# A change to a kernel

A Trainium2 kernel in Tile. Each change is traced through the code before it is run; then its result is given, and at the end why.

## The inputs

The reference program's inputs, by name, type and shape:

~~~text
L0_attn_x: float32 [1, 2048, 128]
L0_attn_Wq: float32 [128, 128]
L0_attn_bq: float32 [128]
L0_attn_Wk: float32 [128, 128]
L0_attn_bk: float32 [128]
L0_attn_Wv: float32 [128, 128]
L0_attn_bv: float32 [128]
L0_attn_Wo: float32 [128, 128]
L0_attn_bo: float32 [128]
L0_ffn_router_w: float32 [16, 128]
L0_ffn_gate_up_proj: float32 [16, 128, 256]
L0_ffn_down_proj: float32 [16, 128, 128]
L0_ffn_shared_gate_w: float32 [512, 128]
L0_ffn_shared_up_w: float32 [512, 128]
L0_ffn_shared_down_w: float32 [128, 512]
L0_c: float32 [1, 128]
L0_wmod: float32 [128, 768]
L1_attn_Wk: float32 [128, 16]
L1_attn_Wv: float32 [128, 16]
L1_attn_Wq: float32 [8, 128, 16]
L1_attn_Wp: float32 [128, 128]
L1_attn_bp: float32 [128]
L1_ffn_W_r: float32 [128, 128]
L1_ffn_W_k: float32 [128, 128]
L1_ffn_W_v: float32 [128, 128]
L1_ffn_mu_r: float32 [128]
L1_ffn_mu_k: float32 [128]
L1_c: float32 [1, 128]
L1_wmod: float32 [128, 768]
~~~

## The kernel

This version passes the check below. Parts that the changes do not touch are left out, as marked.

~~~python
import math
from contextlib import ExitStack
import concourse.bass as bass
import concourse.tile as tile
from concourse import mybir
from concourse.ap import dram_disjoint_views
from concourse.masks import make_identity
from concourse._compat import with_exitstack
F32 = mybir.dt.float32
F32R = mybir.dt.float32r
I32 = mybir.dt.int32
U32 = mybir.dt.uint32
AF = mybir.ActivationFunctionType
ALU = mybir.AluOpType
AX = mybir.AxisListType
PSUM = bass.MemoryType.PSUM
P = 128
T = 2048
NT = T // P
QB = 512
NB = T // QB
TB = QB // P
H0, D0 = 16, 8
H1, D1 = 8, 16
NE = 16
# ... lines 26 to 31 stand in the diff
RT = 64
VW = 9
MASKED = -2.0 ** 100
LOWEST = -3.0e38
V_BQ, V_BK, V_BO, V_C0, V_C1, V_BP, V_MUR, V_MUK, NV = 0, 1, 2, 3, 4, 5, 6, 7, 8
@with_exitstack
def two_layers(ctx: ExitStack, tc: tile.TileContext, a: dict, out: bass.AP):
    nc = tc.nc
    const = ctx.enter_context(tc.tile_pool(name="const", bufs=1))
    ident = const.tile([P, P], F32, name="ident")
    make_identity(nc, ident)
    eps = const.tile([P, 1], F32, name="eps")
    nc.gpsimd.memset(eps, 1e-5)
    def load(name, shape, eng, src=None):
        t = const.tile(shape, F32, name=name + "_sb", tag=name)
        eng.dma_start(out=t, in_=a[name] if src is None else src)
        return t
    x = const.tile([P, NT, P], F32, name="x")
    xv = a["x"].rearrange("(t p) c -> p t c", p=P)
    def load_x(b, eng):
        eng.dma_start(out=x[:, b * TB:(b + 1) * TB, :], in_=xv[:, b * TB:(b + 1) * TB, :])
    load_x(0, nc.sync)
    vec = load("vec", [P, NV], nc.scalar)
    load_x(1, nc.scalar)
    wmod = [load("wmod0", [P, 6 * P], nc.sync)]
    load_x(2, nc.sync)
# ... lines 58 to 63 stand in the diff
    wo0 = load("wo0", [P, P], nc.sync)
    wr0 = load("wr0", [P, NE], nc.sync)
    wsg = load("wsg", [P, NS * P], nc.sync)
    wsu = load("wsu", [P, NS * P], nc.sync)
    wsd = load("wsd", [P, NS, P], nc.sync)
    wk1 = load("wk1", [P, P], nc.sync)
    wv1 = load("wv1", [P, W], nc.sync)
    wq1 = load("wq1", [P, P], nc.sync)
    wq1s = load("wq1s", [P, 4, P], nc.sync)
    wo1 = load("wo1", [P, P], nc.sync)
    wfr = load("wfr", [P, P], nc.sync)
    wfk = load("wfk", [P, P], nc.sync)
    wfv = load("wfv", [P, P], nc.sync)
    def vcol(i, n=1):
        return vec[:, i:i + n]
    last_rows = const.tile([P, 1], F32, name="last_rows")
    nc.vector.tensor_reduce(last_rows, ident[:, 31::32], AX.X, ALU.add)
    mods = []
    sg = const.tile([P, 2], F32, name="sg")
    sc = const.tile([P, 2], F32, name="sc")
    def modulation(layer, ps):
        if layer == 0:
            nc.scalar.activation(sg, vcol(V_C0, 2), AF.Sigmoid)
            nc.vector.tensor_mul(sc, sg, vcol(V_C0, 2))
        for j in range(6):
            nc.tensor.matmul(ps[:, j:j + 1], wmod[layer][:, j * P:(j + 1) * P],
                             sc[:, layer:layer + 1], start=True, stop=True)
        m = const.tile([P, 6], F32, name=f"mod{layer}", tag=f"mod{layer}")
        nc.vector.tensor_copy(m, ps[:, :6])
        for j in (1, 4):
            nc.vector.tensor_scalar_add(m[:, j:j + 1], m[:, j:j + 1], 1.0)
        mods.append(m)
    def gates(layer):
        for j in (2, 5):
            g = mods[layer][:, j:j + 1]
            sign = const.tile([P, 1], F32, name=f"sign{layer}{j}", tag=f"sign{layer}{j}")
            nc.vector.tensor_scalar(sign, g, 0.0, 2.0, ALU.is_ge, ALU.mult)
            nc.vector.tensor_scalar_add(sign, sign, -1.0)
            mag = const.tile([P, 1], F32, name=f"mag{layer}{j}", tag=f"mag{layer}{j}")
            nc.vector.scalar_tensor_tensor(mag, g, -1.0, g, ALU.mult, ALU.max)
            nc.vector.tensor_scalar_max(mag, mag, 0.25)
            nc.vector.tensor_mul(g, sign, mag)
    later = const.tile([P, QB], F32, name="later")
    nc.gpsimd.memset(later, 0.0)
    nc.gpsimd.affine_select(out=later, in_=later, compare_op=ALU.is_ge, fill=MASKED,
                            base=QB - P, pattern=[[-1, QB]], channel_multiplier=1)
    low = const.tile([P, 2, 2], F32, name="low")
    for i, at in enumerate((ident.rearrange("p (r c) -> p r c", c=4)[:, :, 2:4],
# ... lines 112 to 117 stand in the diff
    nc.gpsimd.memset(blank, 0.0)
    iota = const.tile([P, 32], F32, name="iota")
    nc.gpsimd.iota(iota, pattern=[[P, 32]], base=0, channel_multiplier=0,
                   allow_small_or_imprecise_dtypes=True)
    at = [const.tile([P, NE], F32, name=f"at{b}") for b in range(NB + 1)]
    nc.gpsimd.iota(at[0], pattern=[[T, NE]], base=0, channel_multiplier=0,
                   allow_small_or_imprecise_dtypes=True)
    earlier = const.tile([P, NE, NE], F32, name="earlier")
    nc.gpsimd.memset(earlier, float(P))
    nc.gpsimd.affine_select(out=earlier, in_=earlier, compare_op=ALU.is_gt, fill=0.0,
                            base=0, pattern=[[1, NE], [-1, NE]], channel_multiplier=0)
    ones_f = const.tile([P, P], F32, name="ones_f")
    nc.gpsimd.memset(ones_f, 1.0)
    ones_r = const.tile([P, P], F32R, name="ones_r")
    nc.scalar.copy(ones_r, ones_f)
    nc.gpsimd.affine_select(out=ones_f, in_=ones_f, compare_op=ALU.is_gt, fill=0.0,
                            base=0, pattern=[[1, P]], channel_multiplier=-1)
    before_r = const.tile([P, P], F32R, name="before_r")
    nc.scalar.copy(before_r, ones_f)
    rank = const.tile([P, NE], F32, name="rank")
    for e in range(NE):
        nc.gpsimd.memset(rank[:, e:e + 1], float(NE - e))
    def layernorm_T(hT, off, scale, shift, tagp):
        with tc.tile_pool(name=tagp + "_s", bufs=1) as one, \
                tc.tile_pool(name=tagp + "_w", bufs=4) as wp, \
                tc.tile_pool(name=tagp + "_p", bufs=4, space=PSUM) as pp:
# ... lines 144 to 151 left out
            for b in range(NB):
                ps = pp.tile([P, QB], F32, name=f"{tagp}ps{b}", tag="ps")
                for i in range(TB):
                    t = b * TB + i
                    xn = wp.tile([P, P], F32, name=f"{tagp}xn{t}", tag="xn")
                    nc.vector.tensor_scalar(xn, x[:, t, :], mv[:, t, 0:1], rstd[:, t:t + 1],
                                            ALU.subtract, ALU.mult)
                    nc.tensor.transpose(ps[:, i * P:(i + 1) * P], xn, ident)
                nc.scalar.activation(hT[:, off + b * QB:off + (b + 1) * QB], ps, AF.Identity,
                                     bias=shift, scale=scale)
    lnp = ctx.enter_context(tc.tile_pool(name="lnp", bufs=2))
# ... lines 163 to 182 left out
    def normal(b, name, mv, rstd):
        xn = lnp.tile([P, TB, P], F32, name=name + "xn", tag="xn")
# ... lines 185 to 188 left out
    def turn_normal(ps, xn, dst, scale, shift):
        for i in range(TB):
            nc.tensor.transpose(ps[:, i * P:(i + 1) * P], xn[:, i, :], ident)
        nc.scalar.activation(dst, ps, AF.Identity, bias=shift, scale=scale)
    def add_to_x(b, t, ps):
        for i in range(TB):
            nc.tensor.transpose(ps[:, i * P:(i + 1) * P], t[:, i * P:(i + 1) * P], ident)
        xb = x[:, b * TB:(b + 1) * TB, :]
        nc.vector.tensor_tensor(xb, xb, ps.rearrange("p (t c) -> p t c", c=P), ALU.add)
    def split(ps, bias, hi, lo):
        if bias is None:
            nc.scalar.copy(hi, ps)
            nc.vector.tensor_tensor(lo, ps, hi.bitcast(F32), ALU.subtract)
        else:
            nc.scalar.activation(hi, ps, AF.Identity, bias=bias)
            nc.vector.scalar_tensor_tensor(lo, ps, bias, hi.bitcast(F32), ALU.add, ALU.subtract)
    def pair_rows(pool, name, nst):
        t = pool.tile([P, nst], F32, name=name)
        for k in range(nst):
            at = ident.rearrange("p (g w) -> p g w", w=RT)[:, :, 2 * k:2 * k + 2]
            nc.vector.tensor_reduce(t[:, k:k + 1], at, AX.XY, ALU.add)
        return t
    def stack(dst, halves, order, queues, step=4):
        for c in range(4):
            eng = queues[c % len(queues)]
            eng.dma_start(out=dst[c::step].bitcast(F32), in_=halves[order[c]].bitcast(F32))
    def stacked(ps, wS, h, side, tmp, dst):
        nc.tensor.matmul(ps, wS, h, start=True, stop=True)
        nc.scalar.activation(tmp, ps, AF.Copy, scale=low[:, side, 1:2])
        nc.vector.scalar_tensor_tensor(dst, ps, low[:, side, 0:1], tmp.bitcast(F32),
                                       ALU.mult, ALU.add)
    def fold_gate(pool, ps, wo, bo, ga, name):
# ... lines 221 to 223 left out
        for i, v in enumerate((ga, bg)):
            nc.tensor.matmul(ps[:, i * P:(i + 1) * P], v.to_broadcast([P, P]), ident,
                             start=True, stop=True)
        nc.vector.tensor_tensor(wog, wo, ps[:, :P], ALU.mult)
        rows = pool.tile([P, P], F32, name=name + "bgrows")
        nc.scalar.copy(rows, ps[:, P:2 * P])
        return wog, rows
    def add_rows(b, rows):
        xb = x[:, b * TB:(b + 1) * TB, :]
        nc.gpsimd.tensor_tensor(xb, xb, rows.unsqueeze(1).to_broadcast([P, TB, P]), ALU.add)
    def attention(layer, hT, ngrp, dk, scale, causal, kvp, begin, prepare, wq, bq, folded, ended,
                  last, spare=()):
        L = f"a{layer}"
        step = RT // dk
        fused = step > 4
        lag = int(causal)
        S = P // RT
        nst = HG // S
        nrow = S * dk
        with ExitStack() as s:
            qp = s.enter_context(tc.tile_pool(name=L + "q", bufs=2))
            ep = s.enter_context(tc.tile_pool(name=L + "e", bufs=5 + lag))
            op = s.enter_context(tc.tile_pool(name=L + "o", bufs=2))
            ps_s = s.enter_context(tc.tile_pool(name=L + "ps", bufs=3, space=PSUM))
            ps_v = s.enter_context(tc.tile_pool(name=L + "pv", bufs=1, space=PSUM))
            banks = [ps_v.tile([P, QB], F32, name=f"{L}bank{i}", tag=f"bank{i}") for i in range(2)]
            weighing = -1
            def other_bank():
                return banks[(weighing + 1) % 2]
# ... lines 253 to 259 stand in the diff
                ones = kvp.tile([P, nst, P], F32R, name=L + "ones")
                nc.gpsimd.tensor_copy(ones, ones_rows.unsqueeze(2).to_broadcast([P, nst, P]))
            masked = kvp.tile([P, QB], F32, name=L + "masked") if causal else None
            negmax = []
            for i in range(2):
                t = kvp.tile([P, TB, P], F32, name=f"{L}nm{i}", tag=f"nm{i}")
                nc.gpsimd.memset(t, 0.0)
                negmax.append(t)
            units = [(b, grp) for b in range(NB) for grp in range(ngrp)]
            attended = {}
            def project_q(b):
                if b in qS:
                    return
                ps = other_bank()
                nc.tensor.matmul(ps, wq, hT[:, b * QB:(b + 1) * QB], start=True, stop=True)
                hi = kvp.tile([P, QB], F32R, name=f"{L}qh{b}", tag="qh")
                lo = kvp.tile([P, QB], F32R, name=f"{L}ql{b}", tag="ql")
                split(ps, bq, hi, lo)
                t = stacks[b % 2] if fused else kvp.tile([P, P // dk // S, QB], F32R,
                                                         name=f"{L}qS{b}", tag=f"qS{b % 2}")
                if fused and b == 1:
                    nc.gpsimd.memset(t.bitcast(F32), 0.0)
                for st in range(P // dk // S):
                    if fused and b >= 2:
                        nc.sync.dma_start(out=t[31::32, st, :].bitcast(F32), in_=zeros)
                    rows = slice(st * nrow, (st + 1) * nrow)
                    stack(t[:, st, :], (hi[rows], lo[rows]), (0, 0, 1, 1),
                          (nc.sync,), step)
                qS[b] = t
            def first_pass(u):
                b, grp = units[u]
                pm = qp.tile([P, TB, HG, NB], F32, name=f"{L}mx{u}", tag="mx")
                nkb = b + 1 if causal else NB
                def step(i, kb, pair):
                    own = causal and kb == b
                    n = (i + 1) * P if own else QB
                    ps = ps_s.tile([P, 2, QB], F32, name=f"{L}p1_{u}_{i}_{kb}_{pair}", tag="s")
                    for j in range(2):
                        g = 2 * pair + j
                        st, r = grp * nst + g // S, RT * (g % S)
                        nc.tensor.matmul(ps[:, j, :n], qS[b][r:r + RT, st, i * P:(i + 1) * P],
                                         kS(st)[r:r + RT, kb * QB:kb * QB + n],
                                         start=True, stop=True)
                    if not own:
                        nc.vector.tensor_reduce(pm[:, i, 2 * pair:2 * pair + 2, kb], ps,
                                                AX.X, ALU.max)
                    for j in range(2 if own else 0):
                        g = 2 * pair + j
                        nc.vector.tensor_tensor_reduce(
                            masked[:, :n], ps[:, j, :n], later[:, QB - n:], 1.0, LOWEST,
                            ALU.add, ALU.max, pm[:, i, g, kb:kb + 1])
                def largest():
                    nx = qp.tile([P, TB, HG], F32, name=f"{L}nx{u}", tag="nx")
                    nc.vector.tensor_reduce(nx, pm[:, :, :, :nkb], AX.X, ALU.max, negate=True)
                    nm = negmax[u % 2]
                    if fused:
                        parts = [(nm[:, :, :nm_rows].rearrange("p t (g w) -> p t g w", w=2), nx)]
                    else:
                        parts = [(nm.rearrange("p t (g w) -> p t g w", w=RT)[:, :, :, 2 * k:],
                                  nx[:, :, k * S:(k + 1) * S]) for k in range(nst)]
# ... lines 320 to 322 left out
                def turn():
                    nm = negmax[u % 2]
                    mT = qp.tile([nm_rows, QB], F32R, name=f"{L}mT{u}", tag="mT")
                    ps = other_bank()
                    for i in range(TB):
                        nc.tensor.transpose(ps[:, i * P:(i + 1) * P], nm[:, i, :], ident)
                    nc.scalar.copy(mT, ps[:nm_rows])
                    if fused:
                        for k in range(nst):
                            nc.sync.dma_start(
                                out=qS[b][31::32, grp * nst + k, :].bitcast(F32),
                                in_=mT[2 * S * k:2 * S * (k + 1), :].bitcast(F32))
# ... lines 335 to 340 stand in the diff
                b, grp = units[u]
                nk = TB * (b + 1) if causal else NT
                av = banks[u % 2]
                held = {}
                def first_query(kt):
                    return (kt - TB * b) * P if causal and kt >= TB * b else 0
                def score(kt, pair):
                    own = causal and kt >= TB * b
                    q0 = first_query(kt)
                    ps = ps_s.tile([P, 2, QB], F32, name=f"{L}p2_{u}_{kt}_{pair}", tag="s")
                    for j in range(2):
                        g = 2 * pair + j
                        st, r = grp * nst + g // S, RT * (g % S)
                        nc.tensor.matmul(ps[:, j, q0:], kS(st)[r:r + RT, kt * P:(kt + 1) * P],
                                         qS[b][r:r + RT, st, q0:], start=True, stop=fused)
                    assert u in shift
                    for j in range(0 if fused else 2):
                        g = 2 * pair + j
                        r = RT * (g % S)
                        nc.tensor.matmul(ps[:, j, q0:], ones[r:r + RT, g // S, :],
                                         shift[u][r:r + RT, q0:],
                                         start=False, stop=True)
                    e = ep.tile([P, 2, QB], F32, name=f"{L}e_{u}_{kt}_{pair}", tag="e")
                    nc.scalar.activation(e[:, :, q0:], ps[:, :, q0:], AF.Exp, scale=scale)
                    if own:
                        nc.gpsimd.affine_select(
                            out=e[:, :, q0:q0 + P], in_=e[:, :, q0:q0 + P],
                            compare_op=ALU.is_ge, fill=0.0, base=0,
                            pattern=[[0, 2], [1, P]], channel_multiplier=-1)
                    held[kt, pair] = e
                def weigh(kt, c0, c1):
                    nonlocal weighing
                    weighing = u
                    c0 = max(c0, first_query(kt))
                    for g in range(HG):
                        if c0 < c1:
                            nc.tensor.matmul(av[g * W:(g + 1) * W, c0:c1], vA(kt, grp * HG + g),
                                             held[kt, g // 2][:, g % 2, c0:c1],
                                             start=(kt == 0 and c0 == 0), stop=(kt == nk - 1),
                                             skip_group_check=True)
                def steps():
                    for kt in range(nk):
                        for half in range(2):
                            score(kt, 1 - half)
                            yield
                            if len(weights) > lag:
                                weights.pop(0)()
                        for half in range(2):
                            weights.append(lambda kt=kt, half=half: weigh(
                                kt, half * QB // 2, (half + 1) * QB // 2))
                    last = weights.pop()
                    weights.append(lambda: (last(), late.extend(normalise(u, av))))
                return steps()
            def normalise(u, av):
# ... lines 395 to 397 left out
                    attended[b] = op.tile([P, TB, P // dk, dk], F32, name=f"{L}on{b}", tag="on")
                on = attended[b]
                def divide():
                    ps = other_bank()
                    for i in range(TB):
                        nc.tensor.transpose(ps[:, i * P:(i + 1) * P], o[:, i * P:(i + 1) * P],
                                            ident)
                    pv = ps.rearrange("p (t g w) -> p t g w", t=TB, w=W)
                    r = op.tile([P, TB, HG], F32, name=f"{L}r{u}", tag="r")
                    nc.vector.reciprocal(r, pv[:, :, :, dk])
                    nc.vector.tensor_tensor(
                        on[:, :, grp * HG:(grp + 1) * HG, :], pv[:, :, :, :dk],
                        r.unsqueeze(3).to_broadcast([P, TB, HG, dk]), ALU.mult)
                def turn_back():
                    ps = other_bank()
                    for i in range(TB):
                        nc.tensor.transpose(ps[:, i * P:(i + 1) * P],
                                            on[:, i].rearrange("p h d -> p (h d)"), ident)
                    onT = op.tile([P, QB], F32, name=f"{L}onT{b}", tag="onT")
                    nc.scalar.copy(onT, ps)
                    attended[b] = onT
                def project():
                    ps = other_bank()
                    for i in range(TB):
                        nc.tensor.matmul(ps[:, i * P:(i + 1) * P],
                                         attended[b][:, i * P:(i + 1) * P], folded[0],
                                         start=True, stop=True)
                    xb = x[:, b * TB:(b + 1) * TB, :]
# ... lines 426 to 432 stand in the diff
                for u in range(len(units)):
                    b, grp = units[u]
                    if grp == 0 and b == 0:
                        project_q(0)
                    for i, step in enumerate(first_pass(u)):
                        if fused and (grp, i) == (1, LEAD + 4) and b + 1 < NB:
                            project_q(b + 1)
                        if not fused and (grp, i) == (0, 1) and b + 1 < NB:
                            ready.extend(prepare(b + 1, other_bank))
                            ready.append(lambda b=b: project_q(b + 1))
                        step()
                        if ready:
                            ready.pop(0)()
                        yield
                    while grp == ngrp - 1 and ready:
                        ready.pop(0)()
            ends, total = [], 0
            for b, grp in units:
                total += TB * (b + 1 if causal else NB) * HG // 2
                ends.append(total)
            ahead, at = all_first(), 0
            def look_ahead(upto):
                nonlocal at
                while True:
                    if turns:
                        turns[0][0] += 1
                        if turns[0][0] > 2:
                            turns.pop(0)[1]()
                    if at >= min(upto, total):
                        break
                    next(ahead)
                    at += 1
            look_ahead(ends[0] + LEAD)
            for u in range(len(units)):
                steps = second_pass(u)
                size = ends[u] - (ends[u - 1] if u else 0)
                more = ends[u + 1] - ends[u] if u + 1 < len(units) else 0
                for n in range(1, size + 1):
                    next(steps)
                    look_ahead(ends[u] + LEAD + more * n // size)
                    if n == size:
                        next(steps, None)
                    if n == LEAD and u + 1 == len(units):
                        late.extend(ended(other_bank))
                    if spare and u >= 2 and n % 4 == 2:
                        spare.pop(0)()
                    if late and (n % 2 == 1 or u + 1 == len(units)):
                        late.pop(0)()
            while weights:
                weights.pop(0)()
# ... lines 483 to 495 stand in the diff
                                tag="stats")
                mv = wp.tile([P, TB, nc.vector.BN_AGGR_DIM], F32, name=f"ln0mv{b}", tag="mv")
                for i in range(TB):
                    nc.vector.bn_stats(stats[:, i, :], x[:, b * TB + i, :])
                    nc.vector.bn_aggr(mv[:, i, :], stats[:, i, :])
                rstd = wp.tile([P, TB], F32, name=f"ln0rstd{b}", tag="rstd")
                nc.scalar.activation(rstd, mv[:, :, 1], AF.Sqrt, bias=eps)
                got[b] = mv, rstd
            def end(b):
# ... lines 505 to 514 stand in the diff
                end(b)
    a0 = ctx.enter_context(ExitStack())
    pool = a0.enter_context(tc.tile_pool(name="a0kv", bufs=1))
# ... lines 518 to 540 stand in the diff
                nc.tensor.matmul(ps[:, j, :], wk0, hT[:, b * QB:(b + 1) * QB],
# ... lines 542 to 569 stand in the diff
    row = const.tile([P, NT], F32, name="row")
    row_i = const.tile([P, NT], I32, name="row_i")
    sent = dram_disjoint_views(a["sent"], NT)
    def route(b, bank, parts=False):
        got = []
        cols = slice(HOFF + b * QB, HOFF + (b + 1) * QB)
        ts = slice(b * TB, (b + 1) * TB)
        def choose():
            ps = bank()[:, :TB * NE].rearrange("p (t e) -> p t e", e=NE)
            for i in range(TB):
                lo = HOFF + b * QB + i * P
                nc.tensor.matmul(ps[:, i, :], h1[:, lo:lo + P], wr0, start=True, stop=True)
            nc.vector.tensor_reduce(top[:, ts], ps, AX.X, ALU.max)
            r = lnp.tile([P, TB, NE], F32, name=f"ranked{b}", tag="ranked")
            best = lnp.tile([P, TB], F32, name=f"best{b}", tag="best")
            nc.vector.tensor_tensor(r, ps, top[:, ts].unsqueeze(2).to_broadcast([P, TB, NE]),
                                    ALU.is_equal)
            nc.vector.tensor_tensor(r, r, rank.unsqueeze(1).to_broadcast([P, TB, NE]), ALU.mult)
            nc.vector.tensor_reduce(best, r, AX.X, ALU.max)
            nc.vector.tensor_tensor(mine[:, ts, :], r,
                                    best.unsqueeze(2).to_broadcast([P, TB, NE]), ALU.is_equal)
            nc.scalar.activation(topsig[:, ts], top[:, ts], AF.Tanh, scale=0.5)
            nc.vector.tensor_scalar(topsig[:, ts], topsig[:, ts], 0.5, 0.5, ALU.mult, ALU.add)
        def place(bank=bank):
# ... lines 594 to 596 left out
            for i in range(TB):
                t = b * TB + i
                nc.tensor.matmul(ps[:, i + 1:, :], ones_r,
                                 mine[:, t:t + 1, :].to_broadcast([P, TB - i, NE]),
                                 start=False, stop=(i == TB - 1), skip_group_check=True)
            r = lnp.tile([P, TB, NE], F32, name=f"place{b}", tag="ranked")
            nc.vector.tensor_tensor(r, ps[:, :TB, :],
                                    at[b].unsqueeze(1).to_broadcast([P, TB, NE]), ALU.add)
            nc.vector.tensor_tensor(r, r, mine[:, ts, :].bitcast(F32), ALU.mult)
            nc.vector.tensor_reduce(row[:, ts], r, AX.X, ALU.add)
            nc.vector.tensor_copy(row_i[:, ts], row[:, ts])
            nc.vector.tensor_tensor(at[b + 1], at[b], ps[:, TB, :], ALU.add)
        def turn_rows(ps):
            for i in range(TB):
                lo = HOFF + b * QB + i * P
                nc.tensor.transpose(ps[:, i * P:(i + 1) * P], h1[:, lo:lo + P], ident)
            return ps
        def send(ps):
            hs = lnp.tile([P, TB, P], F32, name=f"hs{b}", tag="xn")
            nc.vector.tensor_tensor(hs, ps.rearrange("p (t c) -> p t c", c=P),
                                    topsig[:, ts].unsqueeze(2).to_broadcast([P, TB, P]), ALU.mult)
            for i in range(TB):
                t = b * TB + i
                nc.gpsimd.indirect_dma_start(
                    out=sent[t], in_=hs[:, i, :], in_offset=None,
                    out_offset=bass.IndirectOffsetOnAxis(ap=row_i.bitcast(U32)[:, t:t + 1],
                                                         axis=0))
        if parts:
            return ([lambda: got.extend(moments(b, f"ln1{b}")),
                     lambda: got.append(normal(b, f"ln1{b}", *got)),
                     lambda: turn_normal(bank(), got[2], h1[:, cols], m[:, 4:5], m[:, 3:4]),
# ... lines 628 to 633 left out
    def fold0(bank):
# ... lines 635 to 639 left out
        wog, rows = fold_gate(pool, bank, wo0, vcol(V_BO), m[:, 2:3], "a0")
# ... lines 641 to 644 left out
    def clear(n):
        rows = a["sent"].rearrange("(n p r) c -> n p r c", p=P, r=CLEAR)
# ... lines 647 to 681 left out
    def last0(late, bank, ps_s, ep):
        ordered.enter_context(tc.manual_schedule(engines={
            mybir.EngineType.PE, mybir.EngineType.DVE, mybir.EngineType.Activation}))
        divide, turn_back, project = late
        banks = [ps_s.tile([P, 2, QB], F32, name=f"s0ps{i}", tag="s") for i in range(3)]
# ... lines 687 to 706 left out
        def add():
# ... lines 708 to 721 left out
    hT = h1[:, HOFF:]
    a1 = ctx.enter_context(ExitStack())
    pool1 = a1.enter_context(tc.tile_pool(name="a1kv", bufs=1))
    yx = pool1.tile([P, NT, P], F32, name="yx")
    h2 = pool1.tile([P, T], F32, name="hT2")
    kS1 = pool1.tile([P, T], F32R, name="kS1")
    vA1 = pool1.tile([P, NT, W], F32, name="vA1")
    qS1 = pool1.tile([P, 4, QB], F32R, name="a1qS0", tag="qS0")
    with ExitStack() as s:
# ... lines 731 to 735 left out
        wp = s.enter_context(tc.tile_pool(name="moe", bufs=3))
# ... lines 737 to 740 left out
        sums, waiting = {}, []
# ... lines 742 to 794 left out
        slots = rp.tile([P, NT, NE], F32, name="slots")
        nc.vector.tensor_tensor(slots, mine.bitcast(F32),
                                here.unsqueeze(1).to_broadcast([P, NT, NE]), ALU.mult)
        slot = rp.tile([P, NT], F32, name="slot")
# ... lines 799 to 825 left out
        def down(q):
# ... lines 827 to 833 left out
            nc.vector.tensor_tensor(y[:, :n, :],
                                    ps[:, :n * P].rearrange("p (j f) -> p j f", f=P),
                                    gb.unsqueeze(1).to_broadcast([P, n, P]), ALU.mult)
# ... lines 837 to 849 left out
        for t in range(NT):
            nc.gpsimd.indirect_dma_start(
                out=yx[:, t, :], out_offset=None, in_=a["y_rows"],
                in_offset=bass.IndirectOffsetOnAxis(ap=slot_i.bitcast(U32)[:, t:t + 1], axis=0))
        m = mods[1]
        tmp = [pool1.tile([P, QB], F32R, name=f"a1tmp{i}") for i in range(2)]
        nc.gpsimd.memset(vA1[:, :, D1:D1 + 1], 1.0)
        nc.gpsimd.memset(vA1[:, :, D1 + 1:], 0.0)
        def ready1(b, bank):
# ... lines 859 to 861 left out
            def add():
                added = nc.vector.tensor_tensor(x[:, ts, :], x[:, ts, :], yx[:, ts, :], ALU.add)
# ... lines 864 to 866 left out
            def values():
                ps = bank()[:, :TB * W].rearrange("p (t w) -> p t w", w=W)
                for i in range(TB):
                    lo = b * QB + i * P
                    nc.tensor.matmul(ps[:, i, :], h2[:, lo:lo + P], wv1, start=True, stop=True)
                nc.vector.tensor_copy(vA1[:, ts, :D1], ps[:, :, :D1])
            def keys():
                stacked(bank(), wk1, h2[:, cols], 1, tmp[b % 2], kS1[:, cols])
                add_rows(b, folded1[1])
            return [add,
                    lambda: got.append(normal(b, f"ln2{b}", *got)),
                    lambda: turn_normal(bank(), got[2], h2[:, cols], m[:, 1:2], m[:, 0:1]),
                    keys, values]
        def bank():
            return pt.tile([P, QB], F32, name="a1bank", tag="t")
        pieces = ready1(0, bank)
        values = pieces.pop()
        for st in range(4):
            pieces.append(lambda st=st: stacked(bank(), wq1s[:, st, :], h2[:, :QB], 0,
                                                tmp[(st + 1) % 2], qS1[:, st, :]))
        pieces.insert(-2, values)
        for n in range(len(shared)):
            shared_step()
        while waiting:
            shared_down()
        for piece in pieces:
# ... lines 893 to 899 stand in the diff
    nc.gpsimd.memset(h[:, 0:HOFF], 0.0)
    layernorm_T(h, HOFF, m[:, 4:5], m[:, 3:4], "ln3")
    ov = out.rearrange("(t p) c -> p t c", p=P)
    with ExitStack() as s:
        rp = s.enter_context(tc.tile_pool(name="mixc", bufs=1))
        wp = s.enter_context(tc.tile_pool(name="mix", bufs=2))
        pp = s.enter_context(tc.tile_pool(name="mixp", bufs=2, space=PSUM))
        rest = rp.tile([P, 2], F32, name="rest")
        nc.vector.tensor_scalar(rest, vcol(V_MUR, 2), -1.0, 1.0, ALU.mult, ALU.add)
        for b in range(NB):
            now = h[:, HOFF + b * QB:HOFF + (b + 1) * QB]
            before = h[:, HOFF - 1 + b * QB:HOFF - 1 + (b + 1) * QB]
            mixed = []
            for i in range(2):
                t = wp.tile([P, QB], F32, name=f"mt{b}{i}", tag=f"mt{i}")
                nc.scalar.activation(t, now, AF.Copy, scale=vcol(V_MUR + i))
                y = wp.tile([P, QB], F32, name=f"my{b}{i}", tag=f"my{i}")
                nc.vector.scalar_tensor_tensor(y, before, rest[:, i:i + 1], t, ALU.mult, ALU.add)
                mixed.append(y)
            pr = pp.tile([P, QB], F32, name=f"pr{b}", tag="pr")
            nc.tensor.matmul(pr, wfr, mixed[0], start=True, stop=True)
            pk = pp.tile([P, QB], F32, name=f"pk{b}", tag="pk")
            nc.tensor.matmul(pk, wfk, mixed[1], start=True, stop=True)
            r = wp.tile([P, QB], F32, name=f"r{b}", tag="r")
            nc.scalar.activation(r, pr, AF.Sigmoid)
            k = wp.tile([P, QB], F32, name=f"k{b}", tag="k")
            nc.vector.tensor_scalar_max(k, pk, 0.0)
            k2 = wp.tile([P, QB], F32, name=f"k2{b}", tag="k2")
            nc.gpsimd.tensor_tensor(k2, k, k, ALU.mult)
            pv = pp.tile([P, QB], F32, name=f"pv{b}", tag="pv")
            nc.tensor.matmul(pv, wfv, k2, start=True, stop=True)
            t = wp.tile([P, QB], F32, name=f"ft{b}", tag="ft")
            nc.vector.tensor_tensor(t, r, pv, ALU.mult)
            nc.gpsimd.tensor_scalar_mul(t, t, m[:, 5:6])
            add_to_x(b, t, pp.tile([P, QB], F32, name=f"px{b}", tag="px"))
            nc.sync.dma_start(out=ov[:, b * TB:(b + 1) * TB, :], in_=x[:, b * TB:(b + 1) * TB, :])
def _laid_out(i):
    import numpy as np
    f = np.float32
    def column(v):
        return np.asarray(v, f).reshape(-1, 1)
    a = {}
    a["x"] = np.asarray(i["L0_attn_x"], f).reshape(T, P)
    cols = [i["L0_attn_bq"], i["L0_attn_bk"], i["L0_attn_bo"], i["L0_c"], i["L1_c"],
            i["L1_attn_bp"], i["L1_ffn_mu_r"], i["L1_ffn_mu_k"]]
    a["vec"] = np.concatenate([column(v) for v in cols], axis=1)
    a["wmod0"] = np.asarray(i["L0_wmod"], f)
# ... lines 947 to 952 stand in the diff
    bv = np.ones((H0, VW), f)
    bv[:, :D0] = np.asarray(i["L0_attn_bv"], f).reshape(H0, D0)
    a["bv0"] = bv.reshape(H0 * VW)
    a["wo0"] = np.asarray(i["L0_attn_Wo"], f).T
    a["wr0"] = np.asarray(i["L0_ffn_router_w"], f).T
    a["gate_up"] = np.asarray(i["L0_ffn_gate_up_proj"], f)
    a["down"] = np.asarray(i["L0_ffn_down_proj"], f)
    a["wsg"] = np.asarray(i["L0_ffn_shared_gate_w"], f).T
    a["wsu"] = np.asarray(i["L0_ffn_shared_up_w"], f).T
    a["wsd"] = np.asarray(i["L0_ffn_shared_down_w"], f).T.reshape(NS, P, P).transpose(1, 0, 2)
    a["wq1"] = np.asarray(i["L1_attn_Wq"], f).transpose(1, 0, 2).reshape(P, H1 * D1)
    wq = a["wq1"].reshape(P, 4, P // 4)
    a["wq1s"] = np.repeat(wq, 4, axis=2)
    wk = np.repeat(np.asarray(i["L1_attn_Wk"], f), 4, axis=1)
    a["wk1"] = np.concatenate([wk, wk], axis=1)
    wv1 = np.zeros((P, W), f)
    wv1[:, :D1] = np.asarray(i["L1_attn_Wv"], f)
    a["wv1"] = wv1
    a["wo1"] = np.asarray(i["L1_attn_Wp"], f)
    a["wfr"] = np.asarray(i["L1_ffn_W_r"], f).T
    a["wfk"] = np.asarray(i["L1_ffn_W_k"], f).T
    a["wfv"] = np.asarray(i["L1_ffn_W_v"], f).T
    return {k: np.ascontiguousarray(v) for k, v in a.items()}
def kernel(**inputs):
# ... lines 977 to 983 left out
    for k, n in (("sent", (NE + 1) * T), ("y_rows", SLOTS * P)):
        aps[k] = nc.dram_tensor(k, (n, P), F32, kind="Internal").ap()
    out = nc.dram_tensor("out_0", (T, P), F32, kind="ExternalOutput").ap()
# ... lines 987 to 989 left out
    return r.results[0]["out_0"].reshape(1, T, P)
~~~

## The check

Each version is built for the chip and then run in the instruction-level simulator with its race detector on. The run must end, and the outputs must be finite and agree with the reference within bounds. A version can fail by a data race, a semaphore race, a deadlock, NaN or inf, wrong values, a read of memory that it has not written, or a refusal by the build. The simulator fills memory that was never written with NaN and refuses most reads of bytes that still belong to an earlier tile. Tile gives a tile its slot at its first write; tiles of one tag take their slots in the order in which the code first writes them, while other ready work may be reordered; a deadlock over slots is found when the kernel is built. The race detector takes semaphore waits and drains, with what follows from them, as order. Queue order serves between TensorE's matmuls and transposes, except in the row-tile case below; on another engine it does not order a compute instruction's write after an earlier compute instruction's read, whatever the distance. It also counts as data races, when nothing orders them, two engines on one PSUM bank and 32-partition quadrant, reads included; two matmuls from different row tiles of one tiling mode into one bank and quadrant; and two Pool instructions in which different Q7 cores both read or both write the same 16 partitions, the cores being counted from each operand's start partition. A wait on an engine's compute instruction covers its earlier compute instructions. Most reads of SBUF or PSUM bytes last written under another tensor's name are refused, padding included.

## Change 1, to the kernel above

~~~diff
--- before.py
+++ after.py
@@ -26,6 +26,7 @@
 NS = 4
 SLOTS = NT + NE - 1
 CLEAR = 4
+HOFF = 4
 LEAD = 8
 W = 32
 HG = P // W
@@ -58,6 +59,13 @@
     load_x(3, nc.scalar)
     wk0 = load("wk0", [P, P], nc.scalar)
     wq0 = load("wq0", [P, P], nc.scalar)
+    hpool = ctx.enter_context(tc.tile_pool(name="hpool", bufs=1))
+    h1 = hpool.tile([P, HOFF + T], F32, name="hT1", tag="hT")
+    nc.sync.dma_start(out=h1[:1, 4 * P:4 * P + QB + 4 * P], in_=a["bs0"])
+    nc.scalar.dma_start(out=h1[:, :4 * P], in_=a["ws0"])
+    ws0 = h1[:, :4 * P].rearrange("p (i s c) -> p i s c", i=2, s=2)
+    bs0 = h1[:1, 4 * P:8 * P].rearrange("p (i s c) -> p i s c", i=2, s=2)
+    ones_row = h1[:1, 8 * P:8 * P + QB]
     wv0 = load("wv0", [P, H0 * VW], nc.sync)
     bv0 = load("bv0", [P, H0 * VW], nc.sync, a["bv0"].partition_broadcast(P))
     wmod.append(load("wmod1", [P, 6 * P], nc.sync))
@@ -112,6 +120,11 @@
                             ident.rearrange("p (r c) -> p r c", c=2)[:, :, 1:2])):
         nc.vector.tensor_reduce(low[:, i, 0:1], at, AX.XY, ALU.add)
         nc.vector.tensor_scalar(low[:, i, 1:2], low[:, i, 0:1], -2.0, 1.0, ALU.mult, ALU.add)
+    low0 = const.tile([P, 2, 2], F32, name="low0")
+    for i, at in enumerate((ident.rearrange("p (r c) -> p r c", c=8)[:, :, 2:4],
+                            ident.rearrange("p (r c) -> p r c", c=8)[:, :, 1:4:2])):
+        nc.vector.tensor_reduce(low0[:, i, 0:1], at, AX.XY, ALU.add)
+        nc.vector.tensor_scalar(low0[:, i, 1:2], low0[:, i, 0:1], -2.0, 1.0, ALU.mult, ALU.add)
     zeros = const.tile([4, QB], F32, name="zeros")
     nc.gpsimd.memset(zeros, 0.0)
     blank = const.tile([P, P], F32, name="blank")
@@ -253,7 +266,7 @@
             stacks = [kvp.tile([P, P // dk // S, QB], F32R, name=f"{L}qS{i}", tag=f"qS{i}")
                       for i in range(2 if fused else 0)]
             qS = {}
-            kS, vA, qS[0] = begin(ep, ps_s, stacks)
+            kS, vA, qS[0], ready = begin(ep, ps_s, banks, stacks)
             nm_rows = 2 * HG if fused else P
             if not fused:
                 ones_rows = pair_rows(kvp, L + "onerows", nst)
@@ -335,6 +348,9 @@
                     shift[u] = mT
                 steps = [(lambda i=i, kb=kb, pair=pair: step(i, kb, pair))
                          for i in range(TB) for kb in range(nkb) for pair in range(HG // 2)]
+                if fused and u == 0:
+                    steps = [(lambda i=i, kb=kb, pair=pair: step(i, kb, pair))
+                             for kb in range(nkb) for i in range(TB) for pair in range(HG // 2)]
                 last = steps.pop()
                 return steps + [lambda: (last(), largest(), turns.append([0, turn]))]
             def second_pass(u):
@@ -426,7 +442,7 @@
                     nc.vector.tensor_tensor(xb, xb, ps.rearrange("p (t c) -> p t c", c=P), ALU.add)
                 nc.scalar.copy(o, av)
                 return [divide, turn_back, project] if grp == ngrp - 1 else [divide]
-            shift, late, turns, weights, ready = {}, [], [], [], []
+            shift, late, turns, weights = {}, [], [], []
             if not folded:
                 late.append(lambda: folded.extend(fold0(other_bank())))
             def all_first():
@@ -483,13 +499,10 @@
             assert not spare
             for piece in last(late, other_bank, ps_s, ep):
                 piece()
-    hpool = ctx.enter_context(tc.tile_pool(name="hpool", bufs=1))
-    HOFF = 4
     h = hpool.tile([P, HOFF + T], F32, name="hT0", tag="hT")
     hT = h[:, HOFF:]
-    def first_norm():
-        with tc.tile_pool(name="ln0", bufs=2) as wp, \
-                tc.tile_pool(name="ln0p", bufs=2, space=PSUM) as pp:
+    def first_norm(banks):
+        with tc.tile_pool(name="ln0", bufs=2) as wp:
             got = {}
             def start(b):
                 stats = wp.tile([P, TB, nc.vector.BN_STATS_DIM], F32, name=f"ln0stats{b}",
@@ -505,10 +518,12 @@
                 mv, rstd = got.pop(b)
                 nc.vector.reciprocal(rstd, rstd)
                 xn = normal(b, f"ln0{b}", mv, rstd)
-                turn_normal(pp.tile([P, QB], F32, name=f"ln0ps{b}", tag="ps"), xn,
+                turn_normal(banks[b % 2], xn,
                             hT[:, b * QB:(b + 1) * QB], mods[0][:, 1:2], mods[0][:, 0:1])
             start(0)
-            modulation(0, pp.tile([P, 6], F32, name="mod_ps", tag="mod_ps"))
+            for i in range(3):
+                nc.tensor.matmul(banks[0], ident, later, start=True, stop=True)
+            modulation(0, banks[1])
             for b in range(NB):
                 if b + 1 < NB:
                     start(b + 1)
@@ -518,23 +533,42 @@
     kS0 = pool.tile([P, H0 * RT // P, T], F32R, name="kS0", tag="kS")
     def fill(st):
         nc.scalar.activation(kS0[:, st, :], last_rows.to_broadcast([P, T]), AF.Copy)
-    for st in range(2):
-        fill(st)
-    first_norm()
-    m = mods[0]
-    def begin0(ep, pp, stacks):
+    m = None
+    def begin0(ep, pp, banks, stacks):
+        nonlocal m
         nst = H0 * RT // P
         kS = kS0
-        nc.gpsimd.memset(stacks[0].bitcast(F32), 0.0)
+        nc.gpsimd.memset(stacks[0][:, 2:, :].bitcast(F32), 0.0)
         vA = pool.tile([P, NT, (H0 - 1) * VW + W], F32, name="vA0", tag="vA")
         nc.gpsimd.memset(vA[:, :, H0 * VW:], 0.0)
+        def biased(i, name):
+            ps = pp.tile([P, 2, QB], F32, name=name, tag="s")
+            for st in range(2):
+                nc.tensor.matmul(ps[:, st, :], bs0[:, i, st, :], ones_row, start=True, stop=False)
+            return ps
+        def first_stacks(i, b, ps, dst):
+            for st in range(2):
+                nc.tensor.matmul(ps[:, st, :], ws0[:, i, st, :], hT[:, b * QB:(b + 1) * QB],
+                                 start=False, stop=True)
+            tmp = ep.tile([P, 2, QB], F32, name=f"a0tmp{i}{b}", tag="e").bitcast(F32R)
+            nc.scalar.activation(tmp, ps, AF.Copy, scale=low0[:, i, 1:2])
+            nc.vector.scalar_tensor_tensor(dst, ps, low0[:, i, 0:1], tmp.bitcast(F32),
+                                           ALU.mult, ALU.add)
+        def first_keys(b):
+            first_stacks(1, b, biased(1, f"ks{b}"), kS[:, :2, b * QB:(b + 1) * QB])
+        two = [biased(0, "qs0"), biased(1, "ks0")]
+        first_norm(banks)
+        m = mods[0]
+        first_stacks(0, 0, two[0], stacks[0][:, :2, :])
+        first_stacks(1, 0, two[1], kS[:, :2, :QB])
         qhi = pool.tile([P, QB], F32R, name="a0qh0", tag="qh")
         qlo = pool.tile([P, QB], F32R, name="a0ql0", tag="ql")
-        ps = pp.tile([P, 2, QB], F32, name="pq0", tag="s")
-        nc.tensor.matmul(ps[:, 0, :], wq0, hT[:, :QB], start=True, stop=True)
-        split(ps[:, 0, :], vcol(V_BQ), qhi, qlo)
         hi, lo = (stacks[1].rearrange("p s n -> p (s n)")[:, i * T:(i + 1) * T] for i in range(2))
-        for pair in range(NB // 2):
+        def queries():
+            ps = pp.tile([P, 2, QB], F32, name="pq0", tag="s")
+            nc.tensor.matmul(ps[:, 0, :], wq0, hT[:, :QB], start=True, stop=True)
+            split(ps[:, 0, :], vcol(V_BQ), qhi, qlo)
+        def keys(pair):
             ps = pp.tile([P, 2, QB], F32, name=f"pk{pair}", tag="s")
             for j in range(2):
                 b = 2 * pair + j
@@ -542,28 +576,29 @@
                                  start=True, stop=True)
             cols = slice(pair * 2 * QB, (pair + 1) * 2 * QB)
             split(ps.rearrange("p j n -> p (j n)"), vcol(V_BK), hi[:, cols], lo[:, cols])
-        for st in range(nst):
+        def others(st):
             rows = slice(st * 2 * D0, (st + 1) * 2 * D0)
-            queues = (nc.sync, nc.scalar) if st < 2 else (nc.sync,)
-            if st >= 2:
-                fill(st)
-            stack(kS[:, st, :], (hi[rows], lo[rows]), (0, 1, 0, 1), queues, RT // D0)
-            stack(stacks[0][:, st, :], (qhi[rows], qlo[rows]), (0, 0, 1, 1), queues, RT // D0)
-        for b in range(NB):
-            for pair in range(TB // 2):
-                ps = pp.tile([P, 2, QB], F32, name=f"pv{b}{pair}", tag="s")
-                for j in range(2):
-                    t = b * TB + 2 * pair + j
-                    nc.tensor.matmul(ps[:, j, :H0 * VW], hT[:, t * P:(t + 1) * P], wv0,
-                                     start=True, stop=True)
-                t = b * TB + 2 * pair
-                nc.vector.tensor_tensor(
-                    vA[:, t:t + 2, :H0 * VW], ps[:, :, :H0 * VW],
-                    bv0.unsqueeze(1).to_broadcast([P, 2, H0 * VW]), ALU.add)
-        gates(0)
+            stack(kS[:, st, :], (hi[rows], lo[rows]), (0, 1, 0, 1), (nc.sync,), RT // D0)
+            stack(stacks[0][:, st, :], (qhi[rows], qlo[rows]), (0, 0, 1, 1), (nc.sync,), RT // D0)
+        def values(b, pair):
+            ps = pp.tile([P, 2, QB], F32, name=f"pv{b}{pair}", tag="s")
+            for j in range(2):
+                t = b * TB + 2 * pair + j
+                nc.tensor.matmul(ps[:, j, :H0 * VW], hT[:, t * P:(t + 1) * P], wv0,
+                                 start=True, stop=True)
+            t = b * TB + 2 * pair
+            nc.vector.tensor_tensor(
+                vA[:, t:t + 2, :H0 * VW], ps[:, :, :H0 * VW],
+                bv0.unsqueeze(1).to_broadcast([P, 2, H0 * VW]), ALU.add)
+        pieces = ([lambda: first_keys(1), lambda: keys(0), lambda: first_keys(2), lambda: keys(1),
+                   lambda: (fill(2), first_keys(3)), lambda: (fill(3), queries())]
+                  + [lambda st=st: (others(st), fill(st + 2) if st + 2 < nst else None)
+                     for st in range(2, nst)]
+                  + [lambda b=b, pair=pair: values(b, pair)
+                     for b in range(NB) for pair in range(TB // 2)]
+                  + [lambda: gates(0)])
         return ((lambda st: kS[:, st, :]),
-                (lambda kt, head: vA[:, kt, head * VW:head * VW + W]), stacks[0])
-    h1 = hpool.tile([P, HOFF + T], F32, name="hT1", tag="hT")
+                (lambda kt, head: vA[:, kt, head * VW:head * VW + W]), stacks[0], pieces)
     top = const.tile([P, NT], F32, name="top")
     topsig = const.tile([P, NT], F32, name="topsig")
     mine = const.tile([P, NT, NE], F32R, name="mine")
@@ -893,7 +928,7 @@
             piece()
         ordered.close()
     attention(1, h2, H1 // HG, D1, float(P) ** -0.5, True, pool1,
-              lambda ep, pp, stacks: ((lambda st: kS1), (lambda kt, head: vA1[:, kt, :]), qS1),
+              lambda *_: ((lambda st: kS1), (lambda kt, head: vA1[:, kt, :]), qS1, []),
               ready1, wq1, None, folded1, lambda bank: [], lambda late, *_: late)
     a1.close()
     h = hpool.tile([P, HOFF + T], F32, name="hT3", tag="hT")
@@ -947,6 +982,14 @@
     a["wmod1"] = np.asarray(i["L1_wmod"], f)
     a["wq0"] = np.asarray(i["L0_attn_Wq"], f).T
     a["wk0"] = np.asarray(i["L0_attn_Wk"], f).T
+    ws = np.zeros((P, 2, 2, 2 * D0, RT // D0), f)
+    bs = np.zeros((1, 2, 2, 2 * D0, RT // D0), f)
+    for j, w in enumerate(("q", "k")):
+        ws[:, j, :, :, :4] = a[f"w{w}0"][:, :4 * D0].reshape(P, 2, 2 * D0, 1)
+        bs[:, j, :, :, :4] = np.asarray(i[f"L0_attn_b{w}"], f)[:4 * D0].reshape(2, 2 * D0, 1)
+    bs[:, 1].reshape(2, P)[:, 31::32] = 1.0
+    a["ws0"] = ws.reshape(P, 4 * P)
+    a["bs0"] = np.concatenate([bs.reshape(1, 4 * P), np.ones((1, QB), f)], axis=1)
     wv = np.zeros((H0, VW, P), f)
     wv[:, :D0] = np.asarray(i["L0_attn_Wv"], f).reshape(H0, D0, P)
     a["wv0"] = wv.reshape(H0 * VW, P).T
~~~

### Trace

1. The diff, hunk by hunk.
- `HOFF = 4` moves to module level.
- `hpool` (bufs=1) is opened early. `h1` (name `hT1`, tag `hT`) is created there and written by two DMAs. Views `ws0`, `bs0` and `ones_row` are taken from it.
- `low0` is a new [P,2,2] constant.
- `begin` now gets `banks` and also returns `ready`.
- For `fused and u == 0`, the first-pass steps run with kb outermost.
- The `ready` initialiser is dropped.
- The old `hpool` and `HOFF` lines go, while `h = hpool.tile(... name="hT0", tag="hT")` stays. `first_norm` now uses `banks` instead of its own PSUM pool.
- Three matmuls into `banks[0]` precede `modulation(0, banks[1])`.
- `begin0` builds stacks 0 and 1 by matmul (tags `s` and `e`) and turns the rest into deferred pieces. The old later creation of `h1` goes.
- Layer 1's `begin` becomes `lambda *_` with an empty list.
- The host adds `ws0` and `bs0`.

2. Shapes of the new loads. `h1[:1, 4 * P:4 * P + QB + 4 * P]` is columns 512 to 1535, which is 1024 wide. The host's `bs0` is 4·128 + 512 = 1024. `ws` is (128,2,2,16,8), or 512 columns, and matches `h1[:, :4 * P]`. `ones_row` is columns 1024 to 1535, the host's ones. `h1` has 2052 columns, so everything is in bounds. The lines that declare the inputs are left out.

3. Values in the stacks. Stack row = d·8 + copy, and copies 0 to 3 carry weights. Row 31 is d=3, copy 7, which has zero weight. For the keys, `bs[:, 1].reshape(2, P)[:, 31::32] = 1.0` sets rows 31, 63, 95 and 127 to one, replacing the removed `fill(0)` and `fill(1)`. `low0[:, i, 0:1]` selects copies 2,3 for queries and 1,3 for keys, agreeing with the orders `(0,0,1,1)` and `(0,1,0,1)`. On row 31 of the keys, side 1's slice `1:4:2` excludes copy 7, so low is 0 and the scale is 1, and the row keeps the value 1. The numbers agree.

4. Is each key stack ready before its step? Unit 0 has 4·4·2 = 32 steps, eight per kb. After step 0 `first_keys(1)` is popped, after step 2 `first_keys(2)`, after step 4 `first_keys(3)`. kb=1 starts at step 8, kb=3 at step 24. The pieces number 6 + 6 + 8 + 1 = 21, and the last is popped after step 20. Unit 1 reads stacks 2 and 3, whose `others` pieces come seventh and eighth. `fill(2)` and `fill(3)` come fifth and sixth, before them; `others(2)` fills 4 and `others(5)` fills 7. `project_q(1)` overwrites `stacks[1]`, the home of `hi` and `lo`, only at step 12 of unit 1. The order holds.

5. PSUM in `begin0`. `two` holds two of the three `s` slots. `first_norm` uses only `banks[0]` and `banks[1]`. No third `s` tile is asked for before `first_stacks` frees `two[0]`, so no cycle arises over tag `s`. The warm-up matmuls into `banks[0]` precede the transposes of block 0 on the same engine. Block 2's transposes wait on the ScalarE read of block 0, a tile dependency that Tile tracks. The bias group opens with start=True in its own bank and the weight matmul follows with start=False. It covers the same 128 columns of the array and the same 512 output columns, so the accumulation is intact.

6. Python scope. `m = None` in `two_layers` makes `nonlocal m` legal. `begin(ep, ps_s, banks, stacks)` matches both callees. `ready` is bound before `all_first` runs. For layer 1 it is an empty list, later extended by `prepare`.

7. Tag `hT` in `hpool`. How many slots are there? The pool is opened with `bufs=1`, so there is one, shared by `hT1`, `hT0` and `hT3`. Before the change the first writes came in the order `hT0`, `hT1`, `hT3`. `hT0` was last read by `project_q(3)` in layer 0, and `hT1` took the slot after that.

8. After the change, the first write of `hT1` is `nc.sync.dma_start(out=h1[:1, ...], in_=a["bs0"])`, traced ahead of everything that touches `hT0`. It therefore takes the only slot. The first write of `hT0` is either a memset of its head, if one exists, or the `turn_normal` activation in `first_norm` to `hT[:, b * QB:(b + 1) * QB]`. It needs the slot that `hT1` holds.

9. When is `hT1` released? A release depends on all accessors of that tile. The weight matmuls read `ws0` from it: `nc.tensor.matmul(ps[:, st, :], ws0[:, i, st, :], hT[...], start=False, ...)`. Their other operand is `hT0`. So even the weight loading alone makes a cycle: `hT0` cannot be written until `hT1` is released, and `hT1` cannot be released until a matmul that reads `hT0` has run.

10. Could a second tile close this? The later `h1 = hpool.tile(...)` line is deleted, so `route` writes `h1[:, cols]` into the same tile object and reads it in `choose` and `turn_rows`. `hT = h1[:, HOFF:]` follows too. These accessors push the release later still. No printed line gives the tag another buffer or puts `hT0` in another tag. The cycle does not depend on the schedule: whatever order ready work takes, `hT0` has no slot and `hT1` has a reader behind `hT0`.

11. Remaining places. `low0` is 16 bytes per partition. Pool `ln0` now sits inside the attention pools and adds well under 1 KiB; the SBUF total cannot be formed from the printed lines. The memset of `stacks[0][:, 2:, :]` leaves stacks 0 and 1 to `first_stacks`, which writes both over all 128 rows and all 512 columns. `tmp` is an `e` tile bitcast to F32R, written by ScalarE and read as F32, which is legal.

12. Weighing. The arithmetic, readiness and PSUM use close. The slot cycle on tag `hT` is certain on every schedule and is met when the build allocates slots, before any simulated instruction. The forecast is a deadlock reported by the build.

Verdict before the run: it deadlocks (chance of passing: 5 in 100).

### Result

The version deadlocked.

~~~text
DeadlockException: Deadlock detected!
Tile hT0_177 (needed by I-270, InstActivation from kernel.py::205) is waiting for a slot of tag 'hT' of pool 'hpool' (bufs=1); all of that tag's slots are held by hT1_81.
If the tiles on a line above must be live at the same time, raise bufs= for their tag or give some of them another tag.
  line 1030, in kernel: with tile.TileContext(nc) as tc:
~~~

## Trying a fix

Steps 7 to 9 found this fault. `hT0_177` is the tile that the activation I-270 waits to write; `hT1_81` holds the only slot of tag `hT` (`bufs=1`) through the weight and bias loads. A repair must keep those weights outside that tag, preferably in existing slots that are idle then.

~~~diff
--- before.py
+++ after.py
@@ -61,10 +61,4 @@
     wq0 = load("wq0", [P, P], nc.scalar)
     hpool = ctx.enter_context(tc.tile_pool(name="hpool", bufs=1))
-    h1 = hpool.tile([P, HOFF + T], F32, name="hT1", tag="hT")
-    nc.sync.dma_start(out=h1[:1, 4 * P:4 * P + QB + 4 * P], in_=a["bs0"])
-    nc.scalar.dma_start(out=h1[:, :4 * P], in_=a["ws0"])
-    ws0 = h1[:, :4 * P].rearrange("p (i s c) -> p i s c", i=2, s=2)
-    bs0 = h1[:1, 4 * P:8 * P].rearrange("p (i s c) -> p i s c", i=2, s=2)
-    ones_row = h1[:1, 8 * P:8 * P + QB]
     wv0 = load("wv0", [P, H0 * VW], nc.sync)
     bv0 = load("bv0", [P, H0 * VW], nc.sync, a["bv0"].partition_broadcast(P))
@@ -539,4 +533,11 @@
         nst = H0 * RT // P
         kS = kS0
+        wst = pool.tile([P, 4 * P], F32, name="ws0_sb", tag="qh")
+        nc.scalar.dma_start(out=wst, in_=a["ws0"])
+        ws0 = wst.rearrange("p (i s c) -> p i s c", i=2, s=2)
+        bst = ep.tile([P, 2, QB], F32, name="bs0_sb", tag="e").rearrange("p j n -> p (j n)")
+        nc.sync.dma_start(out=bst[:1, :], in_=a["bs0"])
+        bs0 = bst[:1, :4 * P].rearrange("p (i s c) -> p i s c", i=2, s=2)
+        ones_row = bst[:1, 4 * P:]
         nc.gpsimd.memset(stacks[0][:, 2:, :].bitcast(F32), 0.0)
         vA = pool.tile([P, NT, (H0 - 1) * VW + W], F32, name="vA0", tag="vA")
@@ -600,4 +601,5 @@
         return ((lambda st: kS[:, st, :]),
                 (lambda kt, head: vA[:, kt, head * VW:head * VW + W]), stacks[0], pieces)
+    h1 = hpool.tile([P, HOFF + T], F32, name="hT1", tag="hT")
     top = const.tile([P, NT], F32, name="top")
     topsig = const.tile([P, NT], F32, name="topsig")
~~~

`hT0` is again written first, and `h1` follows its last reader. The weights fit the 512 columns of tag `qh`, whose next writer, `queries`, follows `first_keys(3)`. The 1024 bias and one columns fill an `e` slot; four of five remain for the five temporaries. No SBUF is added for these loads. The main risks are a hidden fault in deferred left-out code, the `ln0` pool's space and the mixed-height accumulation. Chance of passing: 76 in 100.

The patched version passed the check.

The run confirms that the staging leaves tag `hT` free for `hT0` and that the deferred pieces still agree with the reference; the patched version was not run on a chip. It cures the fault for the check. "A repair must keep those weights outside that tag" is too strong: a second slot would also break this cycle, at 8224 more bytes per partition. Given up is the early place of the two loads, now behind the setup loads in code order. No printed line shows the slip elsewhere. That `h1` is first written only after the last read of `hT0` rests on left-out lines, as the layer 0 call is not printed; the pass bears it out.

## Why change 1 failed

Tiles of one tag take their slots in the order of their first writes in the code, and with `bufs=1` the holder must have had its last access before the next tile can be written. The order rule comes from the check's text, the single slot from the code. Before the change `hT0` was written first, and nothing that had to run before its last read touched `hT1`.

On a chip. The build stops while the instructions are being ordered, so no program exists and nothing reaches a chip.

The trace in hindsight. Steps 7 to 9 decided it and hold; step 10 adds later accessors. Recounted: 1024 columns in `bs0` (512 of bias, 512 of ones), 32 first-pass steps, 21 pieces with the last popped after step 20.

Step 8 left open whether a head memset or the activation comes first; the message names an InstActivation. Step 11's "well under 1 KiB" rests on `BN_STATS_DIM` and `BN_AGGR_DIM`, whose values are not printed.

Step 6 was exercised: the message comes from line 1030, the `with tile.TileContext(nc) as tc:` block, where the scheduling is done on leaving it, after its Python had run. The build stopped before any simulation, so steps 3 to 5 were not run in the failing version. The pass of the patched version, which keeps those stacks and deferred pieces, supports them in the simulator only.

To carry over. When a change borrows a tile of a `bufs=1` tag as early staging space, list that tag's tiles by first write, and check that no access to the borrowed tile, its later uses included, needs, directly or through other work, a tile of the same tag that is first written later.
